# A change to a kernel

A Trainium2 kernel in raw Bass. Each change is traced through the code before it is run; then its result is given, and at the end why.

## The inputs

From the reference program:

~~~python
kernel_name = 'mk_gps_d1_gnn_r8_34b063'
~~~

The reference program's inputs, by name, type and shape:

~~~text
x: float32 [6250, 256]
src: int32 [206250]
dst: int32 [206250]
L0_gnn_W: float32 [256, 256]
L0_gnn_b: float32 [256]
L0_mix_w_qkv: float32 [1536, 256]
L0_mix_w_out: float32 [256, 512]
L0_mix_b_out: float32 [256]
L0_ffn_gate_w: float32 [256, 8]
L0_ffn_gate_b: float32 [8]
L0_ffn_w1: float32 [8, 256, 1024]
L0_ffn_b1: float32 [8, 1024]
L0_ffn_w2: float32 [8, 1024, 256]
L0_ffn_b2: float32 [8, 256]
~~~

## The kernel

This version passes the check below. Parts that the changes do not touch are left out, as marked.

~~~python
import concourse.bass as bass
import numpy as np
from concourse import mybir
from collections import namedtuple
from contextlib import ExitStack
F32 = mybir.dt.float32
F32R = mybir.dt.float32r
F16 = mybir.dt.float16
BF16 = mybir.dt.bfloat16
I32 = mybir.dt.int32
ALU = mybir.AluOpType
ACT = mybir.ActivationFunctionType
AX = mybir.AxisListType
P = 128
N = 6250
D = 256
DC = D // P
E = 206250
NB = -(-N // P)
NPAD = NB * P
# ... lines 21 to 37 left out
SLOT = 64
TILES = P // 2
CHUNK = 16
CG = CHUNK // 4
CHUNKS = TILES // CHUNK
GROUP = 4
SLOTS = TILES // GROUP
# ... lines 45 to 50 left out
NE = 8
# ... lines 52 to 60 left out
NQ = NB // 2
EPS = 1e-5
KV_C = 22
H_LATE = {KV_C: (21, 22, 23, *range(24, 35)), KV_C + 1: (*range(35, 40), *range(9)), NQ: (9, 10, 11, *range(40, NB))}
H_POOL = range(12, 21)
N_LATE = sum(len(t) for t in H_LATE.values())
H_TILES = 3
N_TILES = N_LATE - len(H_LATE[NQ]) + H_TILES
HPLACES = (0, 2)
# ... lines 70 to 73 left out
EB = 7
# ... lines 75 to 82 left out
DG = D + NE
GROUPS = ((0, CT // 2), (CT // 2, CT // 4), (CT // 2 + CT // 4, CT - CT // 2 - CT // 4))
UPS = len(GROUPS) * FC
Y_STEPS = 2
NY = 4
# ... lines 88 to 94 stand in the diff
        return ctx.enter_context(nc.sbuf_tensor(name, shape, dt))
    def sem(name):
        return ctx.enter_context(nc.semaphore(name))
    def dram(name, shape, dt=F32):
        return nc.dram_tensor(name, shape, dt, kind="Internal").ap()
    src_pad = dram("src_pad", (E + SLOT,), I32)
# ... lines 101 to 106 stand in the diff
    reg_a = room(early, "reg_a", [P, NB * D])
    reg_c = room(early, "reg_c", [P, 8832])
    reg_e = room(early, "reg_e", [P, 4448])
# ... lines 110 to 116 left out
    reg_b = sb("reg_b", [P, NB * D])
    reg_d = sb("reg_d", [P, 3328])
    xn_all = reg_a[:, 0:NB * D].rearrange("p (t d) -> p t d", t=NB)
    ATN = NB * P // 2
    AT = [reg_a[:, k * ATN:(k + 1) * ATN].bitcast(F16).rearrange("p (h d) -> p h d", h=NB) for k in range(2)]
    HIN, LON = CHUNK * 2 * NB // 2, CHUNK * P // 2
    o = 2 * ATN
# ... lines 124 to 132 stand in the diff
    gx = [reg_b[:, 2 * WN + k * GXN:2 * WN + (k + 1) * GXN].rearrange("p (c d) -> p c d", c=CT) for k in range(2)]
# ... lines 134 to 152 left out
    for _ in range(HBUF):
# ... lines 154 to 182 left out
    slot_src = reg_d[:, 0:NB * SLOT].bitcast(I32).rearrange("p (b j) -> p b j", b=NB)
# ... lines 184 to 190 left out
    v_sb = reg_e[:, 3104:4128].rearrange("p (m d) -> p m d", m=2)
# ... lines 192 to 197 stand in the diff
    mix_inv = reg_e[:, 2560:2560 + DG]
# ... lines 199 to 203 left out
    iota_k = sb("iota_k", [P, SLOT])
    ident = sb("ident", [P, P])
# ... lines 206 to 220 left out
    row_f, row_i = sb("row_f", [P, NB]), sb("row_i", [P, NB], I32)
# ... lines 222 to 227 stand in the diff
    x_idx = sb("x_idx", [P, 1], I32)
# ... lines 229 to 232 left out
    deg_rs = sb("deg_rs", [P, NB])
# ... lines 234 to 236 left out
    norm_bc, gnn_b_bc = sb("norm_bc", [P, D]), sb("gnn_b_bc", [P, D])
    mix_bc, b_out_bc = sb("mix_bc", [P, DG]), sb("b_out_bc", [P, D])
    gate_w_sb = sb("gate_w_sb", [P, DC, NE])
    gate_b_bc = sb("gate_b_bc", [P, NE])
# ... lines 241 to 263 left out
        for _ in range(n - 1):
# ... lines 265 to 275 left out
    bank = [ctx.enter_context(nc.psum_tensor(f"bank{k}", [P, 512], F32)) for k in range(8)]
# ... lines 277 to 286 left out
    agg_ps = bank[0:2]
    tile_ps = [bank[k] for k in (2, 5, 6, 3)]
# ... lines 289 to 294 left out
    total_ps = bank[2][:, 3 * NE:4 * NE]
# ... lines 296 to 302 stand in the diff
    edge_set, end_ready, degin_set, degT_ready, more_set, more_out = (
        sem(n) for n in ("edge_set", "end_ready", "degin_set", "degT_ready", "more_set", "more_out"))
    slots_in, key_int = sem("slots_in"), sem("key_int")
# ... lines 306 to 309 left out
    deg_set = sem("deg_set")
# ... lines 311 to 329 stand in the diff
    unit_set, unit_hi, unit_lo = sem("unit_set"), sem("unit_hi"), sem("unit_lo")
# ... lines 331 to 334 left out
    fin_dve, fin_scaled = sem("fin_dve"), sem("fin_scaled")
    fin_mix, fin_relu, fin_ss, fin_nr, fin_var, fin_sd2, fin_xn2, fin_xn2T, fin_xn2T_out, fin_xn2_hi, fin_xn2_lo = (
        sem(n) for n in ("fin_mix", "fin_relu", "fin_ss", "fin_nr", "fin_var", "fin_sd2", "fin_xn2",
                         "fin_xn2T", "fin_xn2T_out", "fin_xn2_hi", "fin_xn2_lo"))
    fin_gate, tok_st, out_st = sem("fin_gate"), sem("tok_st"), sem("out_st")
    route_d, route_exp, route_hot, route_cum, slot_hot, slot_used, inv_added = (
        sem(n) for n in ("route_d", "route_exp", "route_hot", "route_cum", "slot_hot", "slot_used", "inv_added"))
# ... lines 342 to 348 left out
        sem(n) for n in ("xT_ready", "xT_hi_set", "xT_lo_set", "up_ready", "hid_full_set", "hid_hi_set", "hid_lo_set"))
    down_ready, y_read, y_scaled, y_dve, y_fixed, y_ready = (
        sem(n) for n in ("down_ready", "y_read", "y_scaled", "y_dve", "y_fixed", "y_ready"))
# ... lines 352 to 366 left out
        first = next(places)
        for _ in range(n - 1):
# ... lines 369 to 374 left out
    last_fin = Finish(
        one(D), halves(place_of(D)), one(D), one(D), one(D), one(TOKW), halves(reg_c[:, 0:D]),
        halves(reg_c[:, D:2 * D]), [place_of(D)], *(place_of(1) for _ in range(6)), [place_of(6)], one(2),
        bank[3][:, 0:D].rearrange("p (m d) -> p m d", m=1), halves(bank[5][:, 0:D]))
    rooms = iter(range(2 * D, LON))
    def of_three(n):
        at = [next(rooms) for _ in range(3 * n)]
# ... lines 382 to 391 left out
    def fin_of(q):
# ... lines 393 to 399 stand in the diff
        def pairs(with_rounds):
            if ahead:
                ahead()
                blocks(with_rounds)
            def pair(q):
                gnn(q * 2 + 3, 1, lambda place: first(q, place), with_rounds)
                gnn(q * 2 + 4, 0, lambda place: second(q, place), with_rounds)
            pair(0)
            with eng.Fori(1, NQ - 2) as q:
                pair(q)
            pair(NQ - 2)
        if not ahead:
            blocks(True)
        all_rounds = eng.value_load(more_at[0:1, NB:NB + 1], min_val=0, max_val=XMAX)
# ... lines 414 to 420 stand in the diff
        pair(0)
        with eng.Fori(0, KV_C // 2 - 1) as i:
            pair(i * 2 + 1, 1)
            pair(i * 2 + 2, 0)
# ... lines 425 to 430 stand in the diff
        return isinstance(b, int) and b == n
    def blocks_of(q):
        return 1 if isinstance(q, int) and q == NQ else 2
    def head_cols(h):
        return slice(h * INNER, (h + 1) * INNER)
    def apart(eng):
        eng.sem_inc(passed, 1)
# ... lines 438 to 445 left out
    def sum_part(s):
        return range((s - 1) * NB // (SLOTS - 1), s * NB // (SLOTS - 1)) if s else range(0)
    def last_block(b):
        return fixed(b, NB - 1)
    def h_tiles(q, half):
        first = sum(len(t) for p, t in H_LATE.items() if p < q)
# ... lines 452 to 463 left out
    def if_filled(eng, count, g, work, signals, also=None):
# ... lines 465 to 476 left out
        t0, n = GROUPS[g]
# ... lines 478 to 485 left out
    def _(sp):
# ... lines 487 to 507 left out
        sp.dma_start(wq[:, :, :], wv[:, 0:IC, :]).then_inc(w_in2, 16)
# ... lines 509 to 517 stand in the diff
                n = LAST if rows is x_bias or rows is out else P
            rows = rows[ds(first, n), :]
# ... lines 520 to 584 left out
    def _(pool):
# ... lines 586 to 601 left out
        for half in range(2):
            at = slice(half * DH, (half + 1) * DH)
            g.memset(center[at, at], -1.0 / DH).then_inc(pool_c, 1)
        pool.wait_ge(pool_c, 9)
# ... lines 606 to 616 stand in the diff
        mark(utri[:, :], ALU.is_gt, 0, 1.0, [[-1, P]], 1).then_inc(consts, 1)
        mark(valid[:, :], ALU.is_gt, LAST, 0.0, [[0, 1]], -1).then_inc(consts, 1)
        mark(next_row[:, :], ALU.not_equal, -1, 1.0, [[-1, P]], 1).then_inc(consts, 1)
# ... lines 620 to 640 left out
        def chain(ins):
            n_edge[0] += 1
            ins.then_inc(edge_pool, 1)
            pool.wait_ge(edge_pool, n_edge[0])
# ... lines 645 to 684 left out
        def more(b, rounds):
            def work(r):
# ... lines 687 to 699 left out
                g.indirect_dma_start(out=x_src[:, :], out_offset=None, in_=src_table,
                                     in_offset=bass.IndirectOffsetOnAxis(ap=x_idx[:, 0:1], axis=0)
                                     ).then_inc(x_in_s, 16)
            more_rounds(pool, rounds, work)
        def h_part(tiles):
# ... lines 705 to 712 stand in the diff
        g.dma_start(x_bias[:, :], b_out.rearrange("(a d) -> a d", a=1).to_broadcast([N, D]), accum_op=ALU.add
# ... lines 714 to 719 left out
        def gnn(b, k, fin, with_rounds=True):
            if with_rounds and not fixed(b, 0):
# ... lines 722 to 728 stand in the diff
        pool.wait_ge(out_st, 16 * (NQ + 2))
# ... lines 730 to 733 left out
        def take(k, c, sem_in):
            nc.gpsimd.indirect_dma_start(out=gx[k][:, c, :], out_offset=None, in_=tok_rows[:, :],
                                         in_offset=bass.IndirectOffsetOnAxis(ap=take_idx[k][:, c:c + 1], axis=0),
# ... lines 737 to 803 left out
    def _(act):
# ... lines 805 to 890 left out
        def kv_pair(q, k, rows=0):
# ... lines 892 to 915 left out
        def roots():
            act.wait_ge(deg_set, 1)
            a.activation(deg_sd[:, :], deg[:, :], ACT.Sqrt, scale=HSCALE ** 2).then_inc(deg_rt, 1)
            act.wait_ge(degin_set, 2)
            a.activation(in_sd[:, :], rin[:, :], ACT.Sqrt, scale=HSCALE ** 2).then_inc(deg_rt, 1)
# ... lines 921 to 927 stand in the diff
# ... lines 928 to 989 left out
        def gnn(b, k, fin, with_rounds=True):
            if fixed(b, 1):
                act.wait_ge(h_pool, len(H_POOL))
                act.wait_ge(more_out, 1)
                act.wait_ge(deg_ok, 2)
            for s in range(SLOTS):
                act.wait_ge(tile_ready, b * SLOTS + s + 1)
                apart(act)
                tile_evac(k, s, s % len(tile_ps)).then_inc(tile_out, 1)
                if s == 2 and not last_block(b):
                    key_evac(b + 1, 1 - k)
                if fin:
                    fin(s)
            if not fixed(b, 0):
                more(b - 1, 1 - k, rounds_of(act, b - 1) if with_rounds else None)
        def prepare(b, s):
            if (b, s) == (0, 9):
                act.wait_ge(mix_prep, MIX["r_ready"])
                for m in range(2):
                    ins = a.activation(r_sb[:, 2 * m:2 * m + 2, :].rearrange("p c d -> p (c d)"), r_ps[m][:, :],
                                       ACT.Copy, scale=1.0 / N)
# ... lines 1011 to 1017 stand in the diff
                act.wait_ge(mix_prep, MIX["mix_max"])
                a.activation(mix_bc[:, :], mix_bc[:, :], ACT.Sqrt).then_inc(mix_prep, 1)
# ... lines 1020 to 1030 stand in the diff
                    ins = a.activation(o.junk[m], o.relu[:, m, :], ACT.Square, accum_out=o.ss[:, m:m + 1])
                ins.then_inc(fin_ss, 1)
            if s == 11:
                act.wait_ge(fin_ss, q + 1)
                a.activation(o.nr[:, 0:w], o.ss[:, 0:w], ACT.Sqrt).then_inc(fin_nr, 1)
        def second(q, s):
            w, o = blocks_of(q), fin_of(q)
            if s == 3:
                act.wait_ge(fin_var, q + 1)
                a.activation(o.sd2[:, 0:w], o.mv[:, 0:w, 1], ACT.Sqrt, bias=eps[:, :]).then_inc(fin_sd2, 1)
            if s == 4:
                act.wait_ge(fin_xn2, q + 1)
                a.activation(o.xn2_hl[:, 0, 0:w, :], o.tok[:, 0:w, 0:D], ACT.Copy, scale=HSCALE).then_inc(fin_xn2_hi, 1)
            if s == 11:
                act.wait_ge(fin_xn2T, q + 1)
                a.activation(o.xn2T[:, :, 0:w, :], o.tp_ps[:, :, 0:w, :], ACT.Copy).then_inc(fin_xn2T_out, 1)
            if s == 15:
                exps(q)
# ... lines 1049 to 1054 left out
        def tail():
# ... lines 1056 to 1065 left out
            for s in (3, 4, 11):
# ... lines 1067 to 1073 stand in the diff
        def high_rows(e, ps):
# ... lines 1075 to 1124 left out
    def _(pe):
        t_ = nc.tensor
# ... lines 1127 to 1167 left out
        def early_steps():
# ... lines 1169 to 1175 stand in the diff
            pe.wait_ge(head_set, 1)
# ... lines 1177 to 1212 left out
        def thirds(out_ps, m, right, left=xnT_t):
# ... lines 1214 to 1281 left out
        def block_keys(b, k):
            pe.wait_ge(key_set, b + 1)
            keys_T(key_t[k][:, 0, :], key_t[k][:, 1, :]).then_inc(key_ready, 1)
        def late_pair(q, k):
            def beside(n):
# ... lines 1287 to 1294 left out
                if (q, n) == (NQ - 1, 0):
                    block_keys(0, 0)
                    pe.wait_ge(more_set, 1)
# ... lines 1298 to 1304 stand in the diff
            if (b, s) == (0, 5):
# ... lines 1306 to 1322 left out
        def build(c, s, bk):
            for i in range(GROUP):
                ins = t_.matmul(tile_ps[bk][:, i * 2 * NB:(i + 1) * 2 * NB], lo_ring[c][:, s % CG * GROUP + i, :],
                                hi_ring[c][:, s % CG * GROUP + i, :], start=True, stop=True)
            return ins
# ... lines 1328 to 1334 stand in the diff
            def work(r):
                pe.wait_ge(x_key, r + 1)
# ... lines 1337 to 1347 left out
                pe.wait_ge(x_tile_out, r * SLOTS + SLOTS)
                apart(pe)
# ... lines 1350 to 1385 stand in the diff
                if fixed(q, 0):
                    pe.wait_ge(mix_prep, MIX["mix_set"])
                pe.wait_ge(xT_ld, (q + 1) * 16)
                for m in range(w):
                    ins = thirds(o.mix_ps[:, m, :], m, lambda l, c: mix_hl[:, l, c, 0:D], o.xnT)
                ins.then_inc(fin_mix, 1)
            if s == 14 and not first_pair(q):
                place(q - 1)
# ... lines 1394 to 1416 left out
        def count(q, w=2, o=pair_route):
            pe.wait_ge(route_hot, q + 1)
            for m in range(w):
                t_.matmul(o.cum_ps[:, m, :], utri16[:, :], o.hot[:, m, :], start=True, stop=False)
                for j in range(m):
                    t_.matmul(o.cum_ps[:, m, :], ones16[:, :], o.hot[:, j, :], start=False, stop=False)
                ins = t_.matmul(o.cum_ps[:, m, :], ones16[:, :], routed[:, :], start=False, stop=True)
            ins.then_inc(route_cum, 1)
        def place(q, w=2, o=pair_route):
            pe.wait_ge(slot_hot, q + 1)
            for m in range(w):
                ins = t_.matmul(inv_ps, o.low_hot[:, m, :], o.high_val[:, m, :], start=(m == 0), stop=(m == w - 1))
            ins.then_inc(slot_used, 1)
# ... lines 1430 to 1460 left out
            busy(30)
# ... lines 1462 to 1468 stand in the diff
                    pe.wait_ge(gx_first[p], 32)
# ... lines 1470 to 1524 left out
    def _(dve):
        v_ = nc.vector
        n_pre = [0]
        def link(ins):
            n_pre[0] += 1
            ins.then_inc(dve_pre, 1)
            dve.wait_ge(dve_pre, n_pre[0])
# ... lines 1532 to 1635 left out
        def hist_pair(q, _=0):
# ... lines 1637 to 1650 left out
        def block_ends():
            dve.wait_ge(end_ready, 1)
            v_.tensor_tensor(deg_in[:, :], end_ps, edge_0[:, 0:NB], ALU.subtract).then_inc(degin_set, 1)
# ... lines 1654 to 1672 stand in the diff
            if k == 0:
# ... lines 1674 to 1699 left out
        def late_pair(q, _):
# ... lines 1701 to 1718 left out
            if q == NQ:
                h_low(q, 0)
                mix_input()
                chunk(0, 2, 2).then_inc(tiles_set, 1)
                h_low(q, 1)
# ... lines 1724 to 1741 stand in the diff
                dve.wait_ge(x_in_s, r * 16 + 16)
                left = deg_k[:, ds(b, 1)]
# ... lines 1744 to 1756 left out
                for c in range(CHUNKS):
                    if c:
                        dve.wait_ge(x_tile, r * SLOTS + c * CG)
                    g0 = c * CHUNK
# ... lines 1761 to 1767 stand in the diff
                        dve.wait_ge(tile_ready, b * SLOTS)
                    chunk(k, CHUNKS - 1, RING - 1).then_inc(tiles_set, 1)
                elif not fixed(b, NB - 1):
                    if c == 1:
                        dve.wait_ge(key_out, b + 2)
                    dve.wait_ge(tile_ready, b * SLOTS + c * CG)
# ... lines 1774 to 1792 stand in the diff
# ... lines 1793 to 1800 left out
        def prepare(b, c):
# ... lines 1802 to 1815 left out
            if (b, c) == (2, 3):
# ... lines 1817 to 1828 stand in the diff
                else:
                    dve.sem_inc(fin_dve, ROUTE_STEPS)
                n[0] = ROUTE_STEPS
            if c == 3:
                if not first_pair(q) and not fixed(q, NQ):
                    add_slots(q - 1)
                if not fixed(q, NQ):
                    mix_rows(q)
# ... lines 1837 to 1853 left out
        def mix_rows(q):
            w, o = blocks_of(q), fin_of(q)
            dve.wait_ge(fin_mix, q + 1)
            step(v_.tensor_tensor(o.mixed[:, 0:w, :], o.mix_ps[:, 0:w, :],
# ... lines 1858 to 1867 stand in the diff
                dve.wait_ge(fin_sd2, q + 1)
                step(v_.reciprocal(o.rstd[:, 0:w], o.sd2[:, 0:w]), q)
                for m in range(w):
                    ins = v_.tensor_scalar(o.tok[:, m, 0:D], o.tok[:, m, D:2 * D], o.mv[:, m, 0:1], o.rstd[:, m:m + 1],
                                           ALU.subtract, ALU.mult)
                ins.then_inc(fin_xn2, 1)
            if c == 1:
                dve.wait_ge(fin_xn2_hi, q + 1)
                v_.scalar_tensor_tensor(o.xn2_hl[:, 1, 0:w, :], o.tok[:, 0:w, 0:D], HSCALE, o.xn2_hl[:, 0, 0:w, :],
                                        ALU.mult, ALU.subtract).then_inc(fin_xn2_lo, 1)
# ... lines 1878 to 1897 left out
        def add_slots(p):
            dve.wait_ge(inv_added, p + 1)
            dve.wait_ge(slot_used, p + 2)
            v_.tensor_tensor(inv_acc[:, :], inv_acc[:, :], inv_ps, ALU.add).then_inc(inv_added, 1)
        def route(p, q, w=2, o=pair_route):
# ... lines 1903 to 1929 left out
        def tail():
# ... lines 1931 to 1944 left out
# ... lines 1945 to 1951 stand in the diff
            n_inv[0] += 1
            ins.then_inc(inv_dve, 1)
            dve.wait_ge(inv_dve, n_inv[0])
# ... lines 1955 to 2052 left out
~~~

## The check

Each version is built for the chip and then run in the instruction-level simulator with its race detector on. The run must end, and the outputs must be finite and agree with the reference within bounds. A version can fail by a data race, a semaphore race, a deadlock, NaN or inf, wrong values, a read of memory that it has not written, or a refusal by the build. The simulator fills memory that was never written with NaN and refuses most reads of bytes that still belong to an earlier tile.

## Change 1, to the kernel above

~~~diff
--- before.py
+++ after.py
@@ -88,7 +88,25 @@
 NH = 4
 XB = 6
 XB_ROWS = 250
+GATHERED = (7, 15)
+GB = 2 * len(GATHERED)
+GROUNDS = 56
+GACC = 2
+GSPACE = 28
+HG = 7
+H_GROUPS = (3, 4, 0, 2, 5, 6, 1)
+DENSE = [b for b in range(NB) if b // 2 not in GATHERED]
+AT_POS = {b: p for p, b in enumerate(DENSE)}
+assert NB % HG == 0 and HG * D <= 2048 and GROUNDS % GACC == 0 and GROUNDS <= SLOT
 ROWS_LATE = {1: 2, 2: 3}
+def finish_starts():
+    starts = []
+    for q in range(NQ - 1):
+        ready = 0 if q in GATHERED else (AT_POS[2 * q + 1] + 2) * SLOTS
+        starts.append(max([ready] + [s + GSPACE for s in starts[-1:]]))
+    assert all(s % CG == 0 for s in starts)
+    assert starts[NQ - 2] + 2 * SLOTS == len(DENSE) * SLOTS
+    return starts
 def build(nc, x, src, dst, gnn_w, gnn_b, w_qkv, w_out, b_out, gate_w, gate_b, w1, b1, w2, b2, out):
     ctx = ExitStack()
     def sb(name, shape, dt=F32):
@@ -101,6 +119,7 @@
     xnT_rows = dram("xnT_rows", ((NQ + 1) * P, 4 * D), F16)
     tok_rows = dram("tok_rows", (NPAD, TOKW))
     x_bias = dram("x_bias", (N, D))
+    h_rows = dram("h_rows", (NPAD, D))
     early = ExitStack()
     def room(stack, name, shape, dt=F32):
         return stack.enter_context(nc.sbuf_tensor(name, shape, dt, side="right"))
@@ -124,9 +143,15 @@
     hi_ring = [reg_a[:, o + k * HIN:o + (k + 1) * HIN].bitcast(F16).rearrange("p (t v) -> p t v", t=CHUNK)
                for k in range(RING + 1)]
     o += (RING + 1) * HIN
+    acc = [[[reg_a[:, o + ((g * 2 + m) * GACC + k) * D:o + ((g * 2 + m) * GACC + k + 1) * D] for k in range(GACC)]
+            for m in range(2)] for g in range(2)]
+    o += 4 * GACC * D
+    gat_row = reg_a[:, o:o + 2 * SLOT].bitcast(I32).rearrange("p (m j) -> p m j", m=2)
+    gat_pad = reg_a[:, o + 2 * SLOT:o + 4 * SLOT].rearrange("p (m j) -> p m j", m=2)
+    o += 4 * SLOT
     assert o <= NB * D
     WN = DC * FF
-    h_all = reg_b[:, :].bitcast(F16).rearrange("p (t d) -> p t d", t=NB)
+    h_all = reg_b[:, :].bitcast(F16).rearrange("p (l t d) -> p l t d", l=2, t=NB)
     w1_raw = reg_b[:, 0:WN].rearrange("p (c f) -> p c f", c=DC)
     w2_raw = reg_b[:, WN:2 * WN].rearrange("p (f d) -> p f d", f=FC)
     GXN = CT * TOKW
@@ -192,6 +217,7 @@
     r_sb = reg_e[:, 0:1024].rearrange("p (c d) -> p c d", c=IC)
     bd_sb = reg_e[:, 2048:2560].rearrange("p (c d) -> p c d", c=IC)
     g_s, relu_h, mixed = (reg_e[:, k * 2 * D:(k + 1) * 2 * D].rearrange("p (m d) -> p m d", m=2) for k in range(1, 4))
+    g_alt = reg_e[:, 0:2 * D].rearrange("p (m d) -> p m d", m=2)
     tok_t = reg_e[:, 2048:2048 + 2 * TOKW].rearrange("p (m d) -> p m d", m=2)
     mix_f = reg_e[:, 1024:1024 + DC * DG].rearrange("p (c d) -> p c d", c=DC)
     mix_sq = reg_e[:, 1552:1552 + DG].bitcast(BF16).rearrange("p (c d) -> p c d", c=DC)
@@ -222,6 +248,7 @@
     row_e, row_less = sb("row_e", [P, NB]), sb("row_less", [P, NB])
     edge_0, edge_i = sb("edge_0", [P, NB + 1]), sb("edge_i", [P, NB], I32)
     deg_in, deg_k = sb("deg_in", [P, NB]), sb("deg_k", [P, NB])
+    slots_free = sb("slots_free", [NB, 1])
     most, most_i, more_r = sb("most", [NB, 1]), sb("most_i", [NB, 1], I32), sb("more_r", [NB, 1])
     more_at = sb("more_at", [1, 64], I32)
     in_sd, rin = sb("in_sd", [P, NB]), sb("rin", [P, NB])
@@ -296,7 +323,7 @@
     cum_ps = bank[4][:, 384:384 + 2 * NE].rearrange("p (m e) -> p m e", m=2)
     pads_set, src_in, head_in, pad_src = sem("pads_set"), sem("src_in"), sem("head_in"), sem("pad_src")
     consts, x_in, w_in, pool_c = sem("consts"), [sem(f"x_in{g}") for g in range(4)], sem("w_in"), sem("pool_c")
-    w_in2, ident_set, wkv_in = sem("w_in2"), sem("ident_set"), sem("wkv_in")
+    w_in2, wkv_in = sem("w_in2"), sem("wkv_in")
     head_set, head_cnt, row_set, rows_in = (
         sem("head_set"), sem("head_cnt"), sem("row_set"), sem("rows_in"))
     rows_ok, sums_set = sem("rows_ok"), sem("sums_set")
@@ -311,19 +338,21 @@
     ln_act, ln_var, ln_rec, ln_bias, xn_set = (sem(n) for n in ("ln_act", "ln_var", "ln_rec", "ln_bias", "xn_set"))
     edge_pool = sem("edge_pool")
     h_hi, h_lo, h_pool = sem("h_hi"), sem("h_lo"), sem("h_pool")
-    dve_pre, b_in, gw_in = sem("dve_pre"), sem("b_in"), sem("gw_in")
+    dve_pre, gw_in = sem("dve_pre"), sem("gw_in")
     xnT_set, hw_ready, hw_out = sem("xnT_set"), sem("hw_ready"), sem("hw_out")
     passed, base_set, kv_v = sem("passed"), sem("base_set"), sem("kv_v")
     key_set, key_ready, key_out, tiles_set, tile_ready, tile_out = (
         sem(n) for n in ("key_set", "key_ready", "key_out", "tiles_set", "tile_ready", "tile_out"))
     agg_done, agg_out = sem("agg_done"), sem("agg_out")
-    x_pool, x_in_s, x_dve, x_key, x_keyT, x_keyT_out, x_tiles, x_tile, x_tile_out, x_done = (
-        sem(n) for n in ("x_pool", "x_in_s", "x_dve", "x_key", "x_keyT", "x_keyT_out", "x_tiles", "x_tile",
-                         "x_tile_out", "x_done"))
+    h_stored, idx_set, acc_out = sem("h_stored"), sem("idx_set"), sem("acc_out")
+    x_done = sem("x_done")
+    either = [sem(f"round_or_gather{n}") for n in range(9)]
+    x_pool, x_in_s, x_dve, x_key, x_keyT, x_keyT_out, x_tiles, x_tile, x_tile_out = either
+    acc_in = [[[either[(g * 2 + m) * GACC + k] for k in range(GACC)] for m in range(2)] for g in range(2)]
+    sparse_dve = either[8]
     kvT_ready, kvT_out, xnT_st = sem("kvT_ready"), sem("kvT_out"), sem("xnT_st")
     kv_ready, kv_sq, k_out, kv_dve, kv_root, v_out, dots_done = (
         sem(n) for n in ("kv_ready", "kv_sq", "k_out", "kv_dve", "kv_root", "v_out", "dots_done"))
-    bd_zero = sem("bd_zero")
     wkv_prep, mix_prep = sem("wkv_prep"), sem("mix_prep")
     WKV = {n: i + 1 for i, n in enumerate((
         "sq_set", "n2_ready", "norm_set", "norm_rt"))}
@@ -393,7 +422,12 @@
         return last_fin if isinstance(q, int) and q == NQ else pair_fin
     ds = bass.ds
     XG = [(0, 4), (4, 20), (24, 24)]
-    def main_phase(eng, gnn, prepare, first, second, tail, ahead=None):
+    starts = finish_starts()
+    gs_of = [g_s if q in (0, NQ - 2, NQ - 1) or q % 2 == 0 else g_alt for q in range(NQ)]
+    def active(p, s):
+        at = p * SLOTS + s
+        return [(q, at - starts[q]) for q in range(NQ - 1) if 0 <= at - starts[q] < 2 * SLOTS]
+    def main_phase(eng, gnn, prepare, first, second, tail, sparse, ahead=None):
         def blocks(with_rounds):
             for b in range(3):
                 gnn(b, b % 2, lambda place: prepare(b, place), with_rounds)
@@ -414,7 +448,10 @@
         with eng.If(all_rounds > 0):
             pairs(True)
         with eng.Else():
-            pairs(False)
+            if ahead:
+                ahead()
+                blocks(False)
+            sparse()
         tail()
     def kv_phase(eng, early_steps, pair, late_pair):
         early_steps()
@@ -425,6 +462,12 @@
         pair(KV_C - 1, 1)
         for i in range(KV_C, NQ + 1):
             late_pair(i, i % 2)
+    def finish_slot(first, second, p, s):
+        for q, at in active(p, s):
+            if at < SLOTS:
+                first(q, at)
+            else:
+                second(q, at - SLOTS)
     def first_pair(q):
         return isinstance(q, int) and q == 0
     def fixed(b, n):
@@ -509,9 +552,9 @@
         sp.dma_start(x_bias.rearrange("(p j) d -> p (j d)", p=XB_ROWS), x.rearrange("(p j) d -> p (j d)", p=XB_ROWS)
                      ).then_inc(xb_in, 16)
         sp.dma_start(gate_w_sb[:, :, :], gate_w.rearrange("(c p) d -> p c d", p=P)).then_inc(w_in2, 16)
-        sp.dma_start(gnn_b_bc[:, :], gnn_b.rearrange("(a d) -> a d", a=1).to_broadcast([P, D])).then_inc(b_in, 16)
-        sp.dma_start(b_out_bc[:, :], b_out.rearrange("(a d) -> a d", a=1).to_broadcast([P, D])).then_inc(b_in, 16)
-        sp.dma_start(gate_b_bc[:, :], gate_b.rearrange("(a d) -> a d", a=1).to_broadcast([P, NE])).then_inc(b_in, 16)
+        sp.dma_start(gnn_b_bc[:, :], gnn_b.rearrange("(a d) -> a d", a=1).to_broadcast([P, D])).then_inc(w_in2, 16)
+        sp.dma_start(b_out_bc[:, :], b_out.rearrange("(a d) -> a d", a=1).to_broadcast([P, D])).then_inc(w_in2, 16)
+        sp.dma_start(gate_b_bc[:, :], gate_b.rearrange("(a d) -> a d", a=1).to_broadcast([P, NE])).then_inc(w_in2, 16)
         def pair_rows(rows, q):
             first, n = q * (2 * P), 2 * P
             if blocks_of(q) == 1:
@@ -606,11 +649,16 @@
         def mark(out_, op, base, fill, pattern, mult):
             return g.affine_select(out=out_, in_=out_, compare_op=op, fill=fill, base=base, pattern=pattern,
                                    channel_multiplier=mult)
-        mark(ident[:, :], ALU.not_equal, 0, 1.0, [[-1, P]], 1).then_inc(ident_set, 1)
+        mark(ident[:, :], ALU.not_equal, 0, 1.0, [[-1, P]], 1).then_inc(pool_c, 1)
         mark(center, ALU.not_equal, 0, 1.0 - 1.0 / DH, [[-1, P]], 1).then_inc(pool_c, 1)
-        pool.wait_ge(ident_set, 1)
+        pool.wait_ge(pool_c, 10)
         g.tensor_copy(ident16[:, :], ident[:, :]).then_inc(consts, 1)
         g.memset(eps[:, :], EPS).then_inc(consts, 1)
+        g.memset(slots_free[:, :], float(SLOT - 1)).then_inc(pool_c, 1)
+        pool.wait_ge(pool_c, 12)
+        for n, b in enumerate(b for b in range(NB) if b not in AT_POS):
+            mark(slots_free[:, :], ALU.not_equal, -b, float(2 * SLOT - 1 - GROUNDS), [[0, 1]], 1).then_inc(pool_c, 1)
+            pool.wait_ge(pool_c, 13 + n)
         g.iota(node_2[:, :], pattern=[[2 * P, NB]], base=-1, channel_multiplier=2,
                allow_small_or_imprecise_dtypes=True).then_inc(consts, 1)
         mark(fold, ALU.not_equal, 0, 1.0, [[-1, LOW]], 1).then_inc(consts, 1)
@@ -705,8 +753,8 @@
             for t in tiles:
                 left = h_left[:, t % 2, :]
                 chain(g.tensor_scalar(left, xn_all[:, t, :], deg_rs[:, t:t + 1], None, ALU.mult))
-                chain(g.tensor_copy(h_all[:, t, 0:D], left))
-                g.tensor_tensor(h_all[:, t, D:2 * D], left, h_all[:, t, 0:D], ALU.subtract).then_inc(h_pool, 1)
+                chain(g.tensor_copy(h_all[:, 0, t, :], left))
+                g.tensor_tensor(h_all[:, 1, t, :], left, h_all[:, 0, t, :], ALU.subtract).then_inc(h_pool, 1)
                 if t > H_POOL[0]:
                     pool.wait_ge(h_pool, t - H_POOL[0])
         pool.wait_ge(xb_in, 16)
@@ -722,7 +770,40 @@
                 more(b - 1, rounds_of(pool, b - 1))
         def tail():
             more(NB - 1, rounds_of(pool, NB - 1))
-        main_phase(pool, gnn, lambda b, s: None, lambda q, s: None, lambda q, s: None, tail)
+        def sparse():
+            rows = h_rows.rearrange("(p t) d -> p t d", t=NB)
+            pool.wait_ge(h_pool, len(H_POOL))
+            pool.wait_ge(h_lo, 14)
+            for n, t0 in enumerate(HG * i for i in H_GROUPS):
+                if n == 2:
+                    pool.wait_ge(h_lo, 26)
+                if n == 4:
+                    pool.wait_ge(h_lo, N_LATE)
+                g.dma_start(out=rows[:, t0:t0 + HG, :], in_=h_all[:, 0, t0:t0 + HG, :]).then_inc(h_stored, 16)
+            pool.wait_ge(h_stored, 16 * NB // HG)
+            for t0 in (HG * i for i in H_GROUPS):
+                g.dma_start(out=rows[:, t0:t0 + HG, :], in_=h_all[:, 1, t0:t0 + HG, :], accum_op=ALU.add
+                            ).then_inc(h_stored, 16)
+            pool.wait_ge(h_stored, 2 * 16 * NB // HG)
+            landed = [[[0] * GACC for m in range(2)] for _ in range(2)]
+            for i, q in enumerate(GATHERED):
+                pool.wait_ge(idx_set, i + 1)
+                if i >= 2:
+                    pool.wait_ge(acc_out, 2 * i - 2)
+                for j in range(GROUNDS):
+                    for m in range(2):
+                        k = j % GACC
+                        if j >= GACC:
+                            pool.wait_ge(acc_in[i % 2][m][k], 16 * landed[i % 2][m][k])
+                        at = bass.IndirectOffsetOnAxis(ap=slot_src[:, 2 * q + m, j:j + 1], axis=0)
+                        if j < GACC:
+                            ins = g.indirect_dma_start(out=acc[i % 2][m][k], out_offset=None, in_=h_rows, in_offset=at)
+                        else:
+                            ins = g.indirect_dma_start(out=acc[i % 2][m][k], out_offset=None, in_=h_rows, in_offset=at,
+                                                       compute_op=ALU.add)
+                        ins.then_inc(acc_in[i % 2][m][k], 16)
+                        landed[i % 2][m][k] += 1
+        main_phase(pool, gnn, lambda b, s: None, lambda q, s: None, lambda q, s: None, tail, sparse)
         pool.wait_ge(agg_done, NB)
         pool.wait_ge(inv_set, 1)
         pool.wait_ge(tok_st, 16 * (NQ + 2))
@@ -921,7 +1002,7 @@
         def h_high(q, half):
             for _, t in h_tiles(q, half):
                 act.wait_ge(hw_out, t + 1)
-                a.activation(h_all[:, t, 0:D], xn_all[:, t, :], ACT.Copy, scale=deg_rs[:, t:t + 1]).then_inc(h_hi, 1)
+                a.activation(h_all[:, 0, t, :], xn_all[:, t, :], ACT.Copy, scale=deg_rs[:, t:t + 1]).then_inc(h_hi, 1)
         def late_pair(q, k):
             kv_pair(q, k)
             if q == KV_C:
@@ -1011,7 +1092,7 @@
                 ins.then_inc(mix_prep, 1)
             if (b, s) == (1, 3):
                 act.wait_ge(mix_prep, MIX["m_ready"])
-                act.wait_ge(w_in2, 32)
+                act.wait_ge(w_in2, 80)
                 a.activation(mix_f[:, :, 0:D], m_ps[:, :].rearrange("p (c d) -> p c d", c=DC), ACT.Copy)
                 a.activation(mix_f[:, :, D:DG], gate_w_sb[:, :, :], ACT.Copy).then_inc(mix_prep, 1)
             if (b, s) == (2, 1):
@@ -1020,11 +1101,11 @@
             if (b, s) == (2, 8):
                 act.wait_ge(mix_prep, MIX["mix_unit"])
                 a.activation(mix_hl[:, 0], mix_f, ACT.Copy, scale=HSCALE).then_inc(mix_prep, 1)
-        def first(q, s):
+        def first(q, s, gs=None):
             w, o = blocks_of(q), fin_of(q)
             if s == 8:
                 act.wait_ge(fin_scaled, q * 2 + 2)
-                a.activation(o.relu[:, 0:w, :], o.g[:, 0:w, :], ACT.Relu).then_inc(fin_relu, 1)
+                a.activation(o.relu[:, 0:w, :], (o.g if gs is None else gs)[:, 0:w, :], ACT.Relu).then_inc(fin_relu, 1)
             if s == 9:
                 act.wait_ge(fin_relu, q + 1)
                 for m in range(w):
@@ -1067,7 +1148,14 @@
                 second(NQ, s)
             high_w1(0)
             exps(NQ - 1, last_route)
-        main_phase(act, gnn, prepare, first, second, tail)
+        def sparse():
+            act.wait_ge(tile_out, 3 * SLOTS + len(tile_ps))
+            act.sem_inc(tile_out, GB * SLOTS)
+            act.wait_ge(key_out, 4)
+            act.sem_inc(key_out, GB)
+            for p in range(3, len(DENSE)):
+                gnn(p + GB, p % 2, lambda s: finish_slot(lambda q, at: first(q, at, gs_of[q]), second, p, s), False)
+        main_phase(act, gnn, prepare, first, second, tail, sparse)
         def high_w2(e):
             act.wait_ge(w2_in, (e + 1) * 16)
             a.activation(w2_hi[:, :, :], w2_raw, ACT.Copy).then_inc(w2_hi_set, 1)
@@ -1169,7 +1257,7 @@
             pe.wait_ge(consts, 3)
             t_.matmul(hist_ps, zeros16[:, 0:2 * LOW], zeros16[:, 0:HIGH], start=True, stop=False)
             pe.wait_ge(consts, 6)
-            pe.wait_ge(pool_c, 10)
+            pe.wait_ge(pool_c, 11)
             pe.wait_ge(wkv_in, 16)
             for n in range(4):
                 weights(n)
@@ -1298,7 +1386,7 @@
                     t_.matmul(more_ps, more_r[:, :], utri[0:NB, 0:NB], start=True, stop=True).then_inc(degT_ready, 1)
             kv_pair(q, k, beside)
         kv_phase(pe, early_steps, hist_pair, late_pair)
-        pe.wait_ge(w_in2, 32)
+        pe.wait_ge(w_in2, 80)
         def prepare(b, s):
             if (b, s) == (0, 2):
                 pe.wait_ge(mix_prep, MIX["bd_set"])
@@ -1328,7 +1416,7 @@
         def sum_up(k, parts, first=False, last=False):
             for h in parts:
                 for half in range(2):
-                    ins = t_.matmul(agg_ps[k][:, 0:D], AT[k][:, h, :], h_all[:, h, half * D:(half + 1) * D],
+                    ins = t_.matmul(agg_ps[k][:, 0:D], AT[k][:, h, :], h_all[:, half, h, :],
                                     start=(first and h + half == 0), stop=(last and h == NB - 1 and half == 1))
             return ins
         def more(b, k, rounds):
@@ -1350,36 +1438,37 @@
                 sum_up(k, range(NB)).then_inc(x_done, 1)
             more_rounds(pe, rounds, work)
             t_.matmul(agg_ps[k][:, 0:2], zeros16[:, 0:P], zeros16[:, 0:2], start=False, stop=True).then_inc(agg_done, 1)
+        def gnn_slot(b, k, s, fin, with_rounds):
+            if s % CG == 0:
+                pe.wait_ge(tiles_set, b * CHUNKS + (s // CG + 1))
+            pe.wait_ge(tile_out, b * SLOTS + (s + 1))
+            apart(pe)
+            build(s // CG, s, s % len(tile_ps)).then_inc(tile_ready, 1)
+            if s == 2 and not last_block(b):
+                fin(-1)
+                block_keys(b + 1, 1 - k)
+            if not fixed(b, 0) and sum_part(s):
+                if s == 1:
+                    pe.wait_ge(tile_out, b * SLOTS + len(tile_ps))
+                    apart(pe)
+                    pe.wait_ge(agg_out, b)
+                    apart(pe)
+                    if fixed(b, 1):
+                        pe.wait_ge(h_lo, N_LATE)
+                        pe.wait_ge(h_pool, len(H_POOL))
+                ins = sum_up(1 - k, sum_part(s), True, not with_rounds)
+                if s == SLOTS - 1 and not with_rounds:
+                    ins.then_inc(agg_done, 1)
+            fin(s)
         def gnn(b, k, fin, with_rounds=True):
             for s in range(SLOTS):
-                if s % CG == 0:
-                    pe.wait_ge(tiles_set, b * CHUNKS + (s // CG + 1))
-                pe.wait_ge(tile_out, b * SLOTS + (s + 1))
-                apart(pe)
-                build(s // CG, s, s % len(tile_ps)).then_inc(tile_ready, 1)
-                if s == 2 and not last_block(b):
-                    if k == 0:
-                        fin(-1)
-                    block_keys(b + 1, 1 - k)
-                if not fixed(b, 0) and sum_part(s):
-                    if s == 1:
-                        pe.wait_ge(tile_out, b * SLOTS + len(tile_ps))
-                        apart(pe)
-                        pe.wait_ge(agg_out, b)
-                        apart(pe)
-                        if fixed(b, 1):
-                            pe.wait_ge(h_lo, N_LATE)
-                            pe.wait_ge(h_pool, len(H_POOL))
-                    ins = sum_up(1 - k, sum_part(s), True, not with_rounds)
-                    if s == SLOTS - 1 and not with_rounds:
-                        ins.then_inc(agg_done, 1)
-                fin(s)
+                gnn_slot(b, k, s, fin, with_rounds)
             if not fixed(b, 0) and with_rounds:
                 more(b - 1, 1 - k, rounds_of(pe, b - 1))
-        def first(q, s):
+        def first(q, s, keys=None):
             w, o = blocks_of(q), fin_of(q)
             if s == 5 and not first_pair(q):
-                pe.wait_ge(key_out, min(q * 2 + 5, NB) if isinstance(q, int) else q * 2 + 5)
+                pe.wait_ge(key_out, keys or (min(q * 2 + 5, NB) if isinstance(q, int) else q * 2 + 5))
                 pe.wait_ge(inv_added, q)
                 count(q - 1)
             if s == 6:
@@ -1462,7 +1551,25 @@
         def last_sums():
             kv_sums(NQ, 0)
         pe.wait_ge(more_out, 1)
-        main_phase(pe, gnn, prepare, first, second, tail, last_sums)
+        def sparse():
+            pe.wait_ge(tile_ready, 3 * SLOTS)
+            pe.sem_inc(tile_ready, GB * SLOTS)
+            pe.wait_ge(key_ready, 4)
+            pe.sem_inc(key_ready, GB)
+            pe.wait_ge(agg_done, 2)
+            pe.sem_inc(agg_done, GB)
+            placed = 0
+            for p in range(3, len(DENSE)):
+                b = p + GB
+                def fin(s):
+                    if s == -1:
+                        pe.wait_ge(inv_added, placed + 1)
+                        return
+                    finish_slot(lambda q, at: first(q, at, min(b + (2 if s >= 2 else 1), NB)), second, p, s)
+                for s in range(SLOTS):
+                    gnn_slot(b, p % 2, s, fin, False)
+                    placed += sum(at == 14 and q > 0 for q, at in active(p, s))
+        main_phase(pe, gnn, prepare, first, second, tail, sparse, last_sums)
         def rows_T(e, k, ps):
             for p in ps:
                 if fixed(e, 0):
@@ -1654,19 +1761,20 @@
             dve.wait_ge(degin_set, 1)
             v_.tensor_scalar(rin[:, :], deg_in[:, :], 1.0, None, ALU.max).then_inc(degin_set, 1)
             v_.tensor_scalar(deg_k[:, :], deg_in[:, :], KSTEP, -KSTEP / 2, ALU.mult, ALU.add).then_inc(degin_set, 1)
-        def keys(b, k):
+        def keys(b, k, n=None):
             apart(dve)
             src_b = slot_src[:, ds(b, 1), :].rearrange("p a j -> p (a j)")
             v_.tensor_scalar(key_i[:, 0, :], src_b, P - 1, None, ALU.bitwise_and)
             v_.tensor_scalar(key_i[:, 1, :], src_b, 7, None, ALU.logical_shift_right).then_inc(key_int, 1)
-            dve.wait_ge(key_int, b + 1)
+            dve.wait_ge(key_int, (b if n is None else n) + 1)
             apart(dve)
             v_.scalar_tensor_tensor(key_t[k][:, 0, :], iota_k[:, :], deg_k[:, ds(b, 1)], key_i[:, 0, :], ALU.subtract, ALU.max)
             v_.tensor_copy(key_t[k][:, 1, :], key_i[:, 1, :]).then_inc(key_set, 1)
         def rounds():
             dve.wait_ge(degT_ready, 1)
             link(v_.tensor_reduce(out=most[:, :], in_=degT_ps, op=ALU.max, axis=AX.X))
-            link(v_.tensor_scalar(most_i[:, :], most[:, :], float(SLOT - 1), None, ALU.add))
+            dve.wait_ge(pool_c, 12 + GB)
+            link(v_.tensor_tensor(most_i[:, :], most[:, :], slots_free[:, :], ALU.add))
             link(v_.tensor_scalar(most_i[:, :], most_i[:, :], SLOT.bit_length() - 1, None, ALU.logical_shift_right))
             v_.tensor_scalar(more_r[:, :], most_i[:, :], -1.0, 0.0, ALU.add, ALU.max).then_inc(more_set, 1)
         def degrees(k):
@@ -1724,18 +1832,17 @@
         def h_low(q, half):
             for n, t in h_tiles(q, half):
                 dve.wait_ge(h_hi, n + 1)
-                v_.scalar_tensor_tensor(h_all[:, t, D:2 * D], xn_all[:, t, :], deg_rs[:, t:t + 1], h_all[:, t, 0:D],
+                v_.scalar_tensor_tensor(h_all[:, 1, t, :], xn_all[:, t, :], deg_rs[:, t:t + 1], h_all[:, 0, t, :],
                                         ALU.mult, ALU.subtract).then_inc(h_lo, 1)
         def mix_input():
             dve.wait_ge(dots_done, NB + 2)
-            v_.memset(bd_sb, 0.0).then_inc(bd_zero, 1)
-            dve.wait_ge(bd_zero, 1)
+            link(v_.memset(bd_sb, 0.0))
             for half in range(2):
                 r = slice(half * DH, (half + 1) * DH)
                 ins = v_.tensor_copy(bd_sb[r, :, r], dots_ps[r, :].rearrange("p (c d) -> p c d", c=IC)[:, :, r])
             ins.then_inc(mix_prep, 1)
         kv_phase(dve, early_steps, hist_pair, late_pair)
-        dve.wait_ge(b_in, 48)
+        dve.wait_ge(w_in2, 80)
         dve.wait_ge(more_out, 1)
         def more(b, rounds):
             def work(r):
@@ -1761,7 +1868,7 @@
                     marks(lo_ring[RING], iota_v[:, :], x_kT[:, 0, g0:g0 + CHUNK, :], ALU.is_equal)
                     marks(hi_ring[RING], iota_h[:, :], x_kT[:, 1, g0:g0 + CHUNK, :], ALU.is_equal).then_inc(x_tiles, 1)
             more_rounds(dve, rounds, work)
-        def gnn(b, k, fin, with_rounds=True):
+        def gnn(b, k, fin, with_rounds=True, key_block=None):
             for c in range(CHUNKS):
                 if c == 0:
                     if not fixed(b, 0):
@@ -1774,19 +1881,53 @@
                     chunk(1 - k, c - 1, c - 1).then_inc(tiles_set, 1)
                 if c == 1 and not fixed(b, NB - 1) and not fixed(b, NB - 2):
                     dve.wait_ge(key_ready, b + 1)
-                    keys(b + 2, k)
+                    keys(b + 2 if key_block is None else key_block, k, b + 2)
                 fin(c)
             if not fixed(b, 0):
                 more(b - 1, rounds_of(dve, b - 1) if with_rounds else None)
-        def scaled(b, k):
-            out_ = last_fin.g[:, 0, :] if fixed(b, NB - 1) else g_s[:, k, :]
-            dve.wait_ge(agg_done, b + 1)
+        def scaled(b, k, n=None, gs=g_s):
+            out_ = last_fin.g[:, 0, :] if fixed(b, NB - 1) else gs[:, k, :]
+            dve.wait_ge(agg_done, (b if n is None else n) + 1)
             apart(dve)
             v_.scalar_tensor_tensor(out_, agg_ps[k][:, 0:D], rin[:, ds(b, 1)], norm_bc[:, :], ALU.mult, ALU.mult
                                     ).then_inc(agg_out, 1)
-        def biased(q):
-            w, gs = blocks_of(q), fin_of(q).g
-            dve.wait_ge(agg_out, q * 2 + (w + 2))
+        n_sparse = [0]
+        def sparse_step(ins):
+            n_sparse[0] += 1
+            ins.then_inc(sparse_dve, 1)
+            return n_sparse[0]
+        def gathered(i, q, gs):
+            added = []
+            for m in range(2):
+                for k in range(GACC):
+                    dve.wait_ge(acc_in[i % 2][m][k], 16 * (GROUNDS // GACC) * (i // 2 + 1))
+                for k in range(1, GACC):
+                    ins = v_.tensor_tensor(acc[i % 2][m][0], acc[i % 2][m][0], acc[i % 2][m][k], ALU.add)
+                added.append(sparse_step(ins))
+            for m in range(2):
+                dve.wait_ge(sparse_dve, added[m])
+                v_.scalar_tensor_tensor(gs[:, m, :], acc[i % 2][m][0], rin[:, 2 * q + m:2 * q + m + 1], norm_bc[:, :],
+                                        ALU.mult, ALU.mult).then_inc(acc_out, 1)
+        def gather_rows(q):
+            b = 2 * q
+            shape = [P, 2, SLOT]
+            src_b = slot_src[:, b:b + 2, :]
+            def chain(ins):
+                dve.wait_ge(sparse_dve, sparse_step(ins))
+            v_.tensor_scalar(gat_row, src_b, P - 1, None, ALU.bitwise_and)
+            v_.tensor_tensor(gat_pad, iota_k[:, :].unsqueeze(1).to_broadcast(shape),
+                             deg_k[:, b:b + 2].unsqueeze(2).to_broadcast(shape), ALU.subtract)
+            chain(v_.tensor_scalar(src_b, src_b, 7, None, ALU.logical_shift_right))
+            v_.tensor_scalar(gat_pad, gat_pad, 0.0, float(2 * NPAD), ALU.is_gt, ALU.mult)
+            chain(v_.scalar_tensor_tensor(gat_row, gat_row, float(NB), src_b, ALU.mult, ALU.add))
+            chain(v_.tensor_tensor(gat_row, gat_row, gat_pad, ALU.max))
+            v_.tensor_scalar(src_b, gat_row, float(NPAD - 1), None, ALU.min).then_inc(idx_set, 1)
+        def biased(q, gs=None, done=None):
+            w, gs = blocks_of(q), fin_of(q).g if gs is None else gs
+            if done:
+                dve.wait_ge(*done)
+            else:
+                dve.wait_ge(agg_out, q * 2 + (w + 2))
             apart(dve)
             v_.tensor_tensor(gs[:, 0:w, :], gs[:, 0:w, :], gnn_b_bc[:, :].unsqueeze(1).to_broadcast([P, w, D]), ALU.add
                              ).then_inc(fin_scaled, 2)
@@ -1817,12 +1958,12 @@
                 dve.wait_ge(mix_prep, MIX["mix_hi"])
                 v_.scalar_tensor_tensor(mix_hl[:, 1], mix_f, HSCALE, mix_hl[:, 0], ALU.mult, ALU.subtract
                                         ).then_inc(mix_prep, 1)
-        def first(q, c):
+        def first(q, c, sums=None):
             w, o = blocks_of(q), fin_of(q)
-            if c == 0:
+            if c == 0 and not sums:
                 scaled(q * 2 + 1, 1)
             if c == 1:
-                biased(q)
+                biased(q, *(sums or ()))
                 n[0] = 0
                 if not first_pair(q):
                     route(q - 1, q)
@@ -1858,10 +1999,10 @@
                                   mix_bc[:, 0:D].unsqueeze(1).to_broadcast([P, w, D]), ALU.mult), q)
             dve.wait_ge(x_ld, (NQ + 2) * 16 if fixed(q, NQ) else (q + 1) * 16)
             step(v_.tensor_tensor(o.mixed[:, 0:w, :], o.mixed[:, 0:w, :], o.x[:, 0:w, :], ALU.add), q)
-        def second(q, c):
+        def second(q, c, sparse=False):
             w, o = blocks_of(q), fin_of(q)
             if c == 0:
-                if not isinstance(q, int) or q < NQ - 1:
+                if not sparse and (not isinstance(q, int) or q < NQ - 1):
                     dve.wait_ge(fin_relu, q + 1)
                     scaled(q * 2 + 2, 0)
                 n[0] = ROUTE_STEPS + MIX_STEPS
@@ -1945,7 +2086,39 @@
             choose(NQ - 1, NQ, 3, last_route)
             route(NQ - 1, NQ, 3, last_route)
             add_slots(NQ - 1)
-        main_phase(dve, gnn, prepare, first, second, tail)
+        def sparse():
+            dve.wait_ge(tiles_set, 3 * CHUNKS + CHUNKS - 1)
+            dve.sem_inc(tiles_set, GB * CHUNKS)
+            dve.wait_ge(key_set, 5)
+            dve.sem_inc(key_set, GB)
+            dve.wait_ge(key_int, 5)
+            dve.sem_inc(key_int, GB)
+            dve.wait_ge(agg_out, 3)
+            dve.sem_inc(agg_out, GB)
+            before = [max((p for p in range(q) if gs_of[p] is gs_of[q]), default=-1) for q in range(NQ)]
+            for p in range(3, len(DENSE)):
+                b = p + GB
+                def fin(c):
+                    if c == 0:
+                        of = DENSE[p - 2]
+                        dve.wait_ge(fin_relu, before[of // 2] + 1)
+                        scaled(of, of % 2, b - 2, gs_of[of // 2])
+                    if c == 2 and p - 3 < len(GATHERED):
+                        gather_rows(GATHERED[p - 3])
+                    for q, at in active(p, c * CG):
+                        if q in GATHERED:
+                            done = (acc_out, 2 * GATHERED.index(q) + 2)
+                        else:
+                            done = (agg_out, AT_POS[2 * q + 1] + GB + 3)
+                        if at == 0 and q in GATHERED:
+                            dve.wait_ge(fin_relu, before[q] + 1)
+                            gathered(GATHERED.index(q), q, gs_of[q])
+                        if at < SLOTS:
+                            first(q, at // CG, (gs_of[q], done))
+                        else:
+                            second(q, at // CG - CHUNKS, True)
+                gnn(b, p % 2, fin, False, DENSE[p + 2] if p + 2 < len(DENSE) else None)
+        main_phase(dve, gnn, prepare, first, second, tail, sparse)
         dve.wait_ge(inv_added, NQ + 1)
         n_inv = [0]
         def chain(ins):
~~~

### Trace

1. Hunks in order.
   - Constants and `finish_starts()`.
   - `h_rows` DRAM.
   - `acc`, `gat_row` and `gat_pad` in reg_a; `h_all` re-laid as (l, t, d).
   - `g_alt` in reg_e and `slots_free`.
   - Semaphores: `ident_set`, `b_in` and `bd_zero` go; `h_stored`, `idx_set`, `acc_out` and the shared `either` list come.
   - `main_phase` Else calls `sparse()`; `finish_slot` is added.
   - Bias loads move to `w_in2`.
   - Pool marks on `pool_c`; Pool `sparse` (h stores, gathers).
   - ACT `first(gs)` and `sparse`.
   - PE `gnn_slot`, `first(keys)` and `sparse`.
   - DVE `keys(n)`, `rounds`, `scaled`, `gathered`, `gather_rows`, `biased` and `sparse`.

2. Does the schedule satisfy its asserts? NB=49 and NQ=24, so DENSE has 45 blocks. starts[0]=48, then +32 up to starts[6]=240. q=7 gives 268, q=8 gives 296, q=9 gives 324, then 352, 380, 408, 436, 464. q=15 gives 492, then 520 up to 660, and q=22 gives 688. All are multiples of 4, and 688+32=720=45·16. Both asserts hold.

3. Space in reg_a: 2·ATN=6272. Five hi rings of 784 reach 10192, if RING is 4 and the lo rings lie elsewhere (those lines are not shown). `acc` adds 2048 and `gat` adds 256, giving 12496 ≤ 12544. It fits. `h_all` needs 2·49·256 f16, exactly reg_b.

4. `pool_c`: 9, ident 10, center 11, memset 12, four marks 13 to 16. DVE waits `12 + GB` = 16 and PE waits 11. Pool waits 10 for ident while center may also be in flight. Both increments come from one queue, which the Trainium skill's GPSIMD page makes FIFO on each core, and completion needs all eight cores. The 10th is ident's.

5. `w_in2`: five DMAs make 80, and all printed waits ask for 80, the full sum. Closed.

6. `slots_free`: a gathered block gets 128-1-56=71. A degree of 56 gives 127>>6=1, so no extra rounds; 57 gives 2. This matches GROUNDS.

7. Jumps of the counters by 4 blocks.
   - tile_ready goes 48 to 112; ACT at p=3 (b=7) waits 113.
   - tile_out goes 52 to 116; PE waits 113.
   - tiles_set goes 15 to 31; PE waits 29.
   - agg_done goes 2 to 6; `scaled(1,…,n=5)` waits 6.
   - agg_out goes 3 to 7; PE at b=7 waits 7, and `done` for q=0 is 1+4+3=8, which scaled(1) makes.
   - key_ready and key_out go 4 to 8.
   - The last p=44 is b=48=NB-1. No hang appears here.

8. Gather. The h stores use the row p·49+t, and `gather_rows` builds (src&127)·49 + (src>>7). Pads clamp to 6271, a padding node; whether its h is zero rests on lines left out. Each accumulate waits its own `acc_in` before the next into the same tile, as the DMA page demands. Each accumulator ends at 28·16=448, which DVE awaits. The store waits 14, 26 and N_LATE cover tiles 21–34, 0–6 and the rest; tiles 12–20 come from `h_pool`. Cast and accumulate go through gpsimd, as SWDGE must.

9. `either`: the rounds branch and the gather branch exclude each other, and the tail's rounds are zero when Else ran. Closed by `if all_rounds > 0`.

10. g buffers: q=8 into g_s at p=16 waits fin_relu 7 (relu(6) at slot 248, p=15). q=9 into g_alt at p=18 waits 8 (relu(7) at slot 276, p=17). q=23 at p=44 waits relu(22) at slot 696, p=43. No cycle, no overwrite.

11. Now the PSUM bank of the keys. `cum_ps = bank[4][:, 384:...]`, and `count` waits `key_out` before writing it, which only makes sense if the key transposes lie in the same bank. The same holds for `inv_ps`: `fin(-1)` waits `inv_added` ahead of `block_keys`. The declarations themselves are left out; banks 0 and 1 (agg) and 2, 5, 6, 3 (tiles) are named for other use.

12. Question: can `block_keys` write that bank while DVE still reads `cum_ps`? In the old order count ran at slot 5 of an odd block and place at slot 14, and the next `block_keys` at slot 2 came after `fin(-1)`. Now the phase shifts. Take q=7, start 268: `count(6)` runs at 273 = 17·16+1, slot 1 of p=17. The next PE slot is 2. It builds, runs `fin(-1)`, then `block_keys(b+1)`.

13. `fin(-1)` is `pe.wait_ge(inv_added, placed + 1)`. `placed` counts at==14 with q>0; q=1 to 6 are past, so the wait is 7, i.e. add_slots(5), long done. The read of count(6) is in DVE `route(6, 7)` at at=4, p=17, c=0, after `route_cum`. Other waits at slot 2 are:
   - tile_out, from ACT;
   - agg_out at slot 1, met by `scaled` at c=0 of p=16;
   - key_set b+2, set at c=1 of p=16.
   None follows that read. PE therefore writes the bank immediately after count while DVE reads `cum_ps`.

14. Same for start%16=8 (q=8, 296): count at slot 13, keys at slot 2 of the next block, place at slot 6. Again nothing orders keys after route's read.

15. Place, q=9, start 324: at=14 is 338 = 21·16+2, slot 2. In `gnn_slot`, `block_keys` comes first, then `fin(2)` runs `place(8)`, which waits only `slot_hot`. ACT's `key_evac` reads the key region then. The key_out wait sat at at=5, a block earlier, so PE writes `inv_ps` beside an unordered ACT read. It recurs at starts 436, 548 and 660.

16. The PSUM page says that two engines on one bank × quadrant collide even at disjoint columns. `cum_ps` spans all partitions, so quadrants do not save it.

17. Ranking: counters, space, indices and gather order hold. The first weak place is p=17, PE key transposes against DVE's read of `cum_ps`, then p=21, place against the key evacuation. Both depend on the keys sharing bank 4, which the printed waits imply but no printed line declares. The forecast is a bank conflict that nothing orders.

Verdict before the run: it fails with a data race (chance of passing: 36 in 100).

### Result

The version failed with a data race.

~~~text
PsumBankConflict: PSUM bank conflict (core 0): DVE READ(bank4) and the earlier Activation READ(bank4) both use PSUM bank 4, partitions 0-31, and nothing orders them: the earlier instruction is Activation instruction #929 and engine DVE is only synchronized with Activation instructions through #925.
Prior Instruction I-6344 : ACT Activation wait:S[key_ready]>=23 out=[dt.float16@reg_c_set+11648:[[17664, 128], [1, 256]]] in=[dt.float32@bank4_set:[[512, 128], [1, 128], [0, 2]], 0, 1, 0] func=ActivationFunctionType.Copy  update:S[key_out]++1
Current Instruction I-31459 : DVE TensorTensor wait:S[route_cum]>=7 out=[dt.float32@reg_e_set+4380:[[4448, 128], [1, 16]]] in=[dt.float32@bank4_set+384:[[512, 128], [1, 16]], dt.float16@reg_e_set+8792:[[8896, 128], [1, 16]]] op=AluOpType.mult  update:S[fin_dve]++1
~~~

## Trying a fix

Steps 12 and 13 found it: `key_ready`>=23 is p=17's key evacuation on Activation, `route_cum`>=7 is DVE's read of `count(6)`, both in bank4. Keys must wait for `slot_hot`, as step 14 also needs; step 15's `place` must wait for `key_out`.

~~~diff
--- before.py
+++ after.py
@@ -1480,4 +1480,6 @@
                 ins.then_inc(fin_mix, 1)
             if s == 14 and not first_pair(q):
+                if keys:
+                    pe.wait_ge(key_out, keys)
                 place(q - 1)
         def second(q, s):
@@ -1559,5 +1561,5 @@
             pe.wait_ge(agg_done, 2)
             pe.sem_inc(agg_done, GB)
-            placed = 0
+            placed = counted = 0
             for p in range(3, len(DENSE)):
                 b = p + GB
@@ -1565,4 +1567,6 @@
                     if s == -1:
                         pe.wait_ge(inv_added, placed + 1)
+                        if counted:
+                            pe.wait_ge(slot_hot, counted)
                         return
                     finish_slot(lambda q, at: first(q, at, min(b + (2 if s >= 2 else 1), NB)), second, p, s)
@@ -1570,4 +1574,5 @@
                     gnn_slot(b, p % 2, s, fin, False)
                     placed += sum(at == 14 and q > 0 for q, at in active(p, s))
+                    counted += sum(at == 5 and q > 0 for q, at in active(p, s))
         main_phase(pe, gnn, prepare, first, second, tail, sparse, last_sums)
         def rows_T(e, k, ps):
~~~

At p=17 `counted` is 7, so the keys follow `route(6, 7)`, which DVE runs at c=0 without a later PE slot; no cycle appears. `place` follows the evacuation that Activation makes at slot 2. That `slot_hot` rises inside `route` after the `cum_ps` read is likely: in the tail only `route` stands between `choose` and `add_slots`. Left-out users of banks 4 and 7, or a fault in the gather, may still show. A pass is somewhat more likely than not. Chance of passing: 66 in 100.

The patched version passed the check.

The pass bears out the `slot_hot` wait, which cures the conflict in the message; this version was not run on a chip. The wait on `place` was not tested alone, and "must wait" is an inference, since the bank of `inv_ps` is unprinted. That `slot_hot` rises inside `route` is a guess at left-out lines. The overlap given up is that of key transposes with a pending `route`, and of `place` with the evacuation.

## Why change 1 failed

The deciding rule is in the message and on the PSUM page: two engines in one bank × quadrant must be ordered, reads against reads included. Before the change, `count` at slot 5 of block b=2q+3 waited `q * 2 + 5`, which is b+2, and `place` and `fin(-1)` came before the next keys. The page measured such reads colliding on trn2, so a chip is at risk if the two overlap; not run there.

The trace in hindsight. Steps 12 and 13 decided it, with the right count, slot and missing order. They named PE's key write against DVE's read; the message names the evacuation of those same keys, same cause. Steps 11 and 17 inferred the keys' bank from waits, and the message settles it as bank 4. Step 3's five hi rings and step 8's zero padding rows rest on left-out lines. Step 15's second fault, `place` at slot 2, is no more than likely, since the bank of `inv_ps` is unprinted. Step 14 gives `place` at slot 6 without noting that the same `key_out` wait is missing there. The patched version puts that wait ahead of both, and its `slot_hot` wait closes step 14's own case.

To carry over. When a software-pipelined finish is shifted against the block loop, recompute for each start residue which slot every PSUM user of a shared bank lands on, and check that any two accesses by different engines to one bank and quadrant are still ordered, reads against reads included.
